# A change to a kernel

A Trainium2 kernel in raw Bass for eight cores. Each change is traced through the code before it is run; then its result is given, and at the end why.

## The inputs

From the reference program:

~~~python
kernel_name = 'mk_decoder_preln_d2_seqx_r8_25a1ff'
~~~

The reference program's inputs, by name, type and shape, before any split over the cores:

~~~text
x: float32 [16, 256, 128]
ctx_1024: float32 [16, 64, 128]
itok_BxSx64_0_2047: int32 [16, 256, 64]
mask_Bx1xSxS2_fk1: float32 [16, 1, 256, 64]
L0_attn_Wkv: float32 [128, 2048]
L0_attn_bkv: float32 [2048]
L0_attn_Wq: float32 [128, 1024]
L0_attn_bq: float32 [1024]
L0_attn_Wp: float32 [1024, 128]
L0_attn_bp: float32 [128]
L0_xattn_W_q: float32 [128, 128]
L0_xattn_W_kv_down: float32 [128, 128]
L0_xattn_W_kv_up: float32 [256, 128]
L0_xattn_W_out: float32 [128, 128]
L0_ffn_ln_scale: float32 [128]
L0_ffn_ln_bias: float32 [128]
L0_ffn_gate_w: float32 [8, 128]
L0_ffn_Wg: float32 [8, 128, 256]
L0_ffn_Wu: float32 [8, 128, 256]
L0_ffn_Wd: float32 [8, 256, 128]
L0_ffn_sWg: float32 [128, 256]
L0_ffn_sWu: float32 [128, 256]
L0_ffn_sWd: float32 [256, 128]
L1_attn_f_in_w: float32 [644, 128]
L1_attn_f_conv_w: float32 [384, 4]
L1_attn_f_conv_b: float32 [384]
L1_attn_f_dt_bias: float32 [4]
L1_attn_f_A_log: float32 [4]
L1_attn_f_Dp: float32 [4]
L1_attn_f_norm_w: float32 [256]
L1_attn_f_out_w: float32 [128, 256]
L1_attn_b_in_w: float32 [644, 128]
L1_attn_b_conv_w: float32 [384, 4]
L1_attn_b_conv_b: float32 [384]
L1_attn_b_dt_bias: float32 [4]
L1_attn_b_A_log: float32 [4]
L1_attn_b_Dp: float32 [4]
L1_attn_b_norm_w: float32 [256]
L1_attn_b_out_w: float32 [128, 256]
L1_xattn_W_q: float32 [128, 1024]
L1_xattn_W_k: float32 [128, 1024]
L1_xattn_W_v: float32 [128, 1024]
L1_xattn_W_o: float32 [1024, 128]
L1_ffn_gate_w: float32 [128, 8]
L1_ffn_gate_b: float32 [8]
L1_ffn_expert_w: float32 [8, 128, 128]
L1_ffn_expert_b: float32 [8, 128]
~~~

## The kernel

This version passes the check below. Parts that the changes do not touch are left out, as marked.

~~~python
from contextlib import ExitStack
import concourse.bass as bass
from concourse import mybir
F32 = mybir.dt.float32
F32R = mybir.dt.float32r
I32 = mybir.dt.int32
BF16 = mybir.dt.bfloat16
ALU = mybir.AluOpType
ACT = mybir.ActivationFunctionType
AX = mybir.AxisListType.X
LN_EXP = "natural_log_exp_and_others"
NCORES = 8
P = 128
BALL, S, D = 16, 256, 128
B = BALL // NCORES
U = S // P
NT = B * U
TOK = NT * P
K = 64
EPS = 1e-5
class Scope:
    def __init__(self, nc, stack, prefix, sems):
        self.nc, self.stack, self.prefix, self.sems = nc, stack, prefix, sems
    def sb(self, name, shape, dt=F32):
        return self.stack.enter_context(self.nc.sbuf_tensor(f"{self.prefix}_{name}", shape, dt))
    def ps(self, name, shape, dt=F32):
        return self.stack.enter_context(self.nc.psum_tensor(f"{self.prefix}_{name}", shape, dt))
    def sem(self, name):
        self.sems.append(self.nc.alloc_semaphore(f"{self.prefix}_{name}"))
        return self.sems[-1]
def bcast(ap, n, where):
    return ap.unsqueeze(where).to_broadcast(list(ap.shape[:where]) + [n] + list(ap.shape[where:]))
def product(pe, out, lhsT, rhs):
# ... lines 34 to 39 stand in the diff
        self.eps = m.sb("eps", [P, 1])
        self.n_counted = self.n_norms = 0
    def set_eps(self, pool):
        pool.memset(self.eps[:, :], EPS).then_inc(self.eps_ready, 1)
class Norm:
    def __init__(self, m, name, n, sems):
        self.n, self.sems = n, sems
        self.stats = m.sb(f"{name}_stats", [P, n, 6])
        self.mv = m.sb(f"{name}_mean_var", [P, n, 2])
        self.ln = m.sb(f"{name}_ln_var", [P, n])
        self.rstd = m.sb(f"{name}_rstd", [P, n])
        self.base = sems.n_counted
        sems.n_counted += 2 * n
        sems.n_norms += 1
        self.nth = sems.n_norms
    def count(self, dve, x, t):
# ... lines 56 to 60 left out
    def invert(self, act):
        if self.nth == 1:
            act.wait_ge(self.sems.eps_ready, 1)
        act.wait_ge(self.sems.counted, self.base + 2 * self.n)
        act.activation(self.ln[:, :], self.mv[:, :, 1], ACT.Ln, bias=self.sems.eps[:, 0:1]).then_inc(self.sems.inverted, 1)
        act.wait_ge(self.sems.inverted, 2 * self.nth - 1)
        act.activation(self.rstd[:, :], self.ln[:, :], ACT.Exp, scale=-0.5).then_inc(self.sems.inverted, 1)
# ... lines 68 to 71 left out
class Weights:
    def __init__(self, m, dram, groups):
        self.m, self.dram, self.groups = m, dram, groups
        self.loaded = {group: m.sem(f"{group}_loaded") for group in groups}
        self.on_chip = {n: m.sb(f"w_{n}", list(dram[n].shape), dram[n].dtype) for names in groups.values() for n in names}
    def __getitem__(self, name):
        return self.on_chip[name]
    def start(self, sp, group):
        for name in self.groups[group]:
            every = tuple(slice(None) for _ in self.dram[name].shape)
            sp.dma_start(self.on_chip[name][every], self.dram[name]).then_inc(self.loaded[group], 16)
    def wait(self, eng, group):
        eng.wait_ge(self.loaded[group], 16 * len(self.groups[group]))
def row_counter(m, w, bias):
# ... lines 86 to 135 left out
    def unpack(dve):
# ... lines 137 to 148 left out
        dve.tensor_scalar(bias[:, :, :], named, 0.0, NEVER, ALU.is_equal, ALU.mult).then_inc(counted, 1)
# ... lines 150 to 152 left out
    def finish_bias(dve):
        dve.wait_ge(logged, 1)
        dve.wait_ge(counted, 2)
        dve.tensor_tensor(bias[:, :, :], bias[:, :, :], log, ALU.add).then_inc(counted, 1)
        dve.wait_ge(counted, 3)
    return count_rows, unpack, take_logs, finish_bias
def self_attention(nc, block, stack, x, ident, w, sems, own_norm, all_norm, next_norm, bias):
    H, HD = 16, 64
    HP = H // 2
    Q = B * H
    PP = P // BALL
    NALL = S // PP
    NCH = len(all_norm)
    CT = NALL // NCH
    HT = NALL // U
    NTURN = NALL // 4
    NSTEP = HT // 2
    SCALE = 1.0 / HD**0.5
    m = Scope(nc, stack, "sa", sems)
    xall = m.sb("x_all", [P, NALL, D])
    xallT = m.sb("x_all_T", [D, NALL, P])
# ... lines 174 to 196 stand in the diff
    ps_s = [m.ps(f"ps_s{u}", [P, 512]) for u in range(2)]
    ps_x = [m.ps(f"ps_x{n}", [P, 512]) for n in range(2)]
    own_ready, own_turned, own_high, own_low = (m.sem(n) for n in ("own_ready", "own_turned", "own_high", "own_low"))
    a_mm, a_high, a_low, qbias_mm, qbias_ready = (m.sem(n) for n in ("a_mm", "a_high", "a_low", "qbias_mm", "qbias_ready"))
    crow_mm, crow_ready, q_mm, q_ready, m_mm, m_ready = (m.sem(n) for n in ("crow_mm", "crow_ready", "q_mm", "q_ready", "m_mm", "m_ready"))
# ... lines 202 to 215 stand in the diff
    def o_view(u, half, k):
        at = P * u + PP * IN * half
        return oT[:, :, :, at : at + PP * IN].rearrange("d b h (i k e) -> d k (b h) i e", k=PP // 2, e=2)[:, k, :, :, :]
    def o_bank(u, half, k):
        return psum_bank[o_banks[u][half][k]].rearrange("d (i e q) -> d q i e", e=2, q=Q)
    OWN_TILES = 5
    def normalise(eng, n, tiles, ready):
        for g in tiles:
            tile = xall[:, CT * n + g, :]
            all_norm[n].tile(eng, tile, tile, g).then_inc(ready, 1)
    @block.sync
# ... lines 227 to 234 stand in the diff
            if name not in ("own", "sa_bq"):
# ... lines 236 to 241 stand in the diff
        for n in range(NCH):
            all_norm[n].ready(pool)
# ... lines 244 to 270 stand in the diff
            if last >= OWN_TILES:
                pe.wait_ge(xn_pool, (CT - OWN_TILES) * n + last + 1 - OWN_TILES)
            if j >= 2:
                pe.wait_ge(xallT_ready, j - 1)
            else:
                pe.wait_ge(qbias_ready, 1)
# ... lines 277 to 309 stand in the diff
                    for e in range(2):
                        s2, i_all = PP // 2 * (HT * u + i) + k, HT * u + i
                        mm = pe.matmul(ps_s[u][Q * k : Q * k + Q, BALL * (2 * i + e) : BALL * (2 * i + e) + BALL],
                                       qk[:, s2, :, :, e].rearrange("d b h -> d (b h)"),
                                       xallT[:, i_all, BALL * (2 * k + e) : BALL * (2 * k + e) + BALL],
# ... lines 315 to 361 stand in the diff
                for k in range(4):
                    rows, i_u = slice(2 * BALL * k, 2 * BALL * k + 2 * BALL), IN * half + i
                    mm = pe.matmul(psum_bank[o_banks[u][half][k]][:, 2 * Q * i : 2 * Q * i + 2 * Q], xall[rows, HT * u + i_u, :],
                                   probsT[rows, u, i_u, :], start=True, stop=True)
# ... lines 366 to 371 stand in the diff
                at_bank, at = place(h)
                mm = pe.matmul(y, oT[:, b, h, P * u : P * u + P], mh[:, at_bank, at, :], start=False, stop=(n == H - 1))
            if b == B - 1:
# ... lines 375 to 380 stand in the diff
        project(0, 1)
        project(1, 0)
        project(1, 1)
    @block.scalar
    def _(act):
        act.preload_act_table_set(LN_EXP)
        own_norm.invert(act)
        act.wait_ge(own_turned, 1)
        act.activation(xnT[:, 0, :], ps_s[1][:, :], ACT.Copy).then_inc(own_high, 1)
# ... lines 390 to 456 stand in the diff
    @block.vector
    def _(dve):
        w.wait(dve, "own")
        for t in range(NT):
            own_norm.count(dve, x[:, t, :], t)
        own_norm.finish(dve)
        own_norm.ready(dve)
        for t in range(NT):
            own_norm.tile(dve, xn[:, t, :], x[:, t, :], t).then_inc(own_ready, 1)
        def statistics(n):
            dve.wait_ge(all_loaded[n], 16)
            for g in range(CT):
                all_norm[n].count(dve, xall[:, CT * n + g, :], g)
            all_norm[n].finish(dve)
        def apply(n):
            all_norm[n].ready(dve)
            normalise(dve, n, range(OWN_TILES), xn_ready)
        def split_a(n):
            dve.wait_ge(a_high, n + 1)
            dve.tensor_tensor(ah[:, 1, n, :, :], ps_o[:, n, :].rearrange("p (c d) -> p c d", d=D), ah[:, 0, n, :, :],
# ... lines 477 to 494 stand in the diff
            if u:
                dve.wait_ge(soft, 6 * u)
# ... lines 497 to 502 stand in the diff
            dve.reciprocal(rinv[:, :], rowsum[:, :]).then_inc(soft, 1)
            dve.wait_ge(soft, 6 * u + 4)
            dve.wait_ge(zeroed, 2)
            if u:
                dve.wait_ge(probsT_ready, u)
            for e in range(2):
                pick = lambda ap: ap.rearrange("p (i e) t -> p i e t", e=2)[:, :, e, :]
                dve.tensor_tensor(spread[:, :, e, e, :], pick(probs[:, :, :]),
                                  pick(bcast(rinv[:, :], BALL, 2)), ALU.mult).then_inc(soft, 1)
            dve.wait_ge(soft, 6 * u + 6)
            dve.transpose(probsT[:, u, :, :].rearrange("p i (e q) -> p i e q", e=2),
                          spread[:, :, :, :, :].rearrange("p i e f t -> p i e (f t)")).then_inc(probsT_ready, 1)
        def add(u):
            dve.wait_ge(projected, u + 1)
            some = slice(B * u, B * u + B)
            dve.tensor_tensor(x[:, some, :], x[:, some, :], psum_bank[y_bank[u]][:, 0 : B * D].rearrange("p (b d) -> p b d", b=B),
# ... lines 519 to 529 left out
class ExpertHalves:
    def __init__(self, keep, w):
        self.raw = [w["ge_wg"], w["ge_wu"]]
        _, self.experts, f = w.dram["ge_wg"].shape
# ... lines 534 to 538 left out
        self.parts = [(n, slice(e, e + 3)) for e in range(0, self.experts, 3) for n in range(2)]
# ... lines 540 to 552 left out
    def copy_high(self, act, i):
        n, some = self.parts[i]
        act.activation(self.halves[n][:, 0, some, :], self.raw[n][:, some, :], ACT.Copy).then_inc(self.high, 1)
    def subtract(self, pool, i):
        n, some = self.parts[i]
        pool.wait_ge(self.high, i + 1)
        pool.tensor_tensor(self.halves[n][:, 1, some, :], self.raw[n][:, some, :], self.halves[n][:, 0, some, :], ALU.subtract).then_inc(self.low, 1)
class CrossContext:
    H, HD = 16, 64
    HP = H // 2
    SCALE = 1.0 / HD**0.5
    def __init__(self, keep, w):
        self.w = w
        self.keyed = keep.sb("keyed", [D, B, self.H, K])
        self.valued = keep.sb("valued", [P, B, self.HP, D])
        self.mask = keep.sb("mask_scaled", [P, NT, K])
    def begin(self, m):
        self.blocks = {n: m.sb(f"{n}_blocks", [P, B, self.HP, 2, K]) for n in ("key", "value")}
# ... lines 571 to 580 left out
    def project(self, pe, which):
# ... lines 582 to 586 left out
        for c in range(self.HP):
# ... lines 588 to 591 left out
    def copy_blocks(self, act, which, half):
        act.wait_ge(self.zeroed, 2)
        act.wait_ge(self.project_mm, (2 if which == "value" else 0) + half + 1)
        for e in range(2):
            rows = slice(K * e, K * e + K)
            src = self.banks[half][rows, :].rearrange("p (c b k) -> p c b k", c=4, b=B)
            act.activation(self.blocks[which][rows, :, 4 * half : 4 * half + 4, e, :].rearrange("p b c k -> p c b k"), src,
                           ACT.Copy).then_inc(self.block_ready, 1)
    def fold(self, pe, j):
# ... lines 601 to 608 left out
        else:
            b, half = (j - 4) // 2, (j - 4) % 2
            for i in range(4):
                c = 4 * half + i
# ... lines 613 to 615 left out
    def copy_folded(self, act, j):
        act.wait_ge(self.fold_mm, j + 1)
        bank = self.banks[j % 2]
        if j < 4:
            op = act.activation(self.keyed[:, :, 4 * j : 4 * j + 4, :].rearrange("p b (c e) k -> p c b (e k)", c=2),
                                bank[:, :].rearrange("p (c b k) -> p c b k", c=2, b=B), ACT.Copy, scale=self.SCALE)
        else:
            b, half = (j - 4) // 2, (j - 4) % 2
            op = act.activation(self.valued[:, b, 4 * half : 4 * half + 4, :], bank[:, :].rearrange("p (c d) -> p c d", d=D), ACT.Copy)
        op.then_inc(self.folded, 1)
def gathered_attention(nc, block, stack, x, ident, w, sems, norm, next_norm, bias, halves, cross):
    H, HD = 16, 8
    HP, VW = H // 2, 2 * (HD + 1)
    SCALE = 1.0 / HD**0.5
    HK = H * K
# ... lines 631 to 633 left out
    keys = m.sb("keys", [P, B, H, K])
    vals = m.sb("vals", [P, B, HP, VW])
    xn = m.sb("xn", [P, B, U, D])
    xnT = m.sb("xnT", [P, B, U * P])
    qT = m.sb("qT", [P, B, U * P])
    logits = m.sb("logits", [P, 2, H, K])
    rowmax = m.sb("rowmax", [P, 2, H])
    shifted = m.sb("shifted", [P, 2, H, K])
    probs = m.sb("probs", [P, 2, HK])
    probsT = m.sb("probsT", [P, 2, HP, P])
    rinv = m.sb("rinv", [P, 2, HP, 2])
    o = m.sb("o", [P, U, D])
    oT = m.sb("oT", [P, U, P])
    ps_s = m.ps("ps_s", [P, H, K])
    ps_p = m.ps("ps_p", [P, HP, P])
    ps_m = m.ps("ps_m", [P, 512])
    ps_o = m.ps("ps_o", [P, 512])
# ... lines 651 to 653 left out
    ps_q = [ps_m[:, 0 : U * P], ps_o[:, 0 : U * P]]
    ctx_mm, ctx_ready, key_mm, key_ready = (m.sem(n) for n in ("ctx_mm", "ctx_ready", "key_mm", "key_ready"))
    val_mm, val_ready, keys_ready, ones_ready = (m.sem(n) for n in ("val_mm", "val_ready", "keys_ready", "ones_ready"))
    xn_ready, xn_turned, xnT_ready, q_mm, qT_ready = (m.sem(n) for n in ("xn_ready", "xn_turned", "xnT_ready", "q_mm", "qT_ready"))
    scored, logits_ready, max_ready, shifted_ready = (m.sem(n) for n in ("scored", "logits_ready", "max_ready", "shifted_ready"))
# ... lines 659 to 663 left out
    def _(pool):
        w.wait(pool, "ga")
        w.wait(pool, "ge")
        for h2 in range(2):
            col = vals[:, :, :, h2 * (HD + 1) + HD].rearrange("p b c -> p (b c)")
            pool.tensor_copy(col, bcast(pmask[:, h2], B * HP, 1)).then_inc(ones_ready, 1)
        cross.zero(pool)
        pool.wait_ge(key_ready, 1)
        for b in range(B):
            pool.tensor_tensor(keys[:, b, :, :], bcast(kT[:, b, :], H, 1), bcast(hmask[:, :], K, 2), ALU.mult).then_inc(keys_ready, 1)
# ... lines 674 to 677 left out
    def _(pe):
# ... lines 679 to 686 left out
        halves.gate_bias(pe, ps_o)
        def turn_x(b):
            pe.wait_ge(xn_ready, U * b + U)
            if b:
                pe.wait_ge(xnT_ready, b)
            for u in range(U):
                mm = pe.transpose(ps_p[:, 4 * b + u, :], xn[:, b, u, :], ident[:, :])
            mm.then_inc(xn_turned, 1)
        def queries(b):
            pe.wait_ge(xnT_ready, b + 1)
            if b:
                pe.wait_ge(halves.gbias_ready, 1)
            pe.matmul(ps_q[b], w["ga_qT"][:, :], xnT[:, b, :], start=True, stop=True).then_inc(q_mm, 1)
        def scores(n):
            b, u = n // U, n % U
            if n:
                pe.wait_ge(logits_ready, n)
            else:
                pe.wait_ge(val_ready, 1)
                pe.wait_ge(ones_ready, 2)
            if u == 0:
                pe.wait_ge(qT_ready, b + 1)
                pe.wait_ge(keys_ready, b + 1)
            for half in range(2):
                mm = pe.matmul(ps_s[:, 8 * half : 8 * half + 8, :], qT[:, b, P * u : P * u + P], keys[:, b, 8 * half : 8 * half + 8, :],
                               start=True, stop=True)
            mm.then_inc(scored, 1)
        def turn_probs(n):
# ... lines 715 to 717 left out
            for c in range(HP):
                mm = pe.transpose(ps_p[:, c, :], probs[:, n % 2, P * c : P * c + P], ident[:, :])
                if c % 4 == 3:
                    mm.then_inc(probs_turned, 1)
        def attend(n):
# ... lines 723 to 725 left out
            for c in range(HP):
                mm = pe.matmul(ps_o[:, VW * c : VW * c + VW], probsT[:, n % 2, c, :], vals[:, n // U, c, :], start=True, stop=True)
            mm.then_inc(attended, 1)
        def turn_o(b):
            pe.wait_ge(o_ready, U * b + U)
            if b:
                pe.wait_ge(x_out, b)
            for u in range(U):
                mm = pe.transpose(ps_m[:, P * u : P * u + P], o[:, u, :], ident[:, :])
            mm.then_inc(o_turned, 1)
        def project(b):
            pe.wait_ge(oT_ready, b + 1)
            for u in range(U):
                mm = pe.matmul(ps_m[:, 256 + P * u : 256 + P * u + P], oT[:, u, :], w["ga_outT"][:, :], start=True, stop=True)
            mm.then_inc(projected, 1)
        for b in range(B):
            turn_x(b)
            queries(b)
        scores(0)
        cross.project(pe, "value")
        scores(1)
        cross.fold(pe, 0)
        turn_probs(0)
        scores(2)
# ... lines 750 to 752 left out
        scores(3)
# ... lines 754 to 769 left out
    def _(act):
        act.wait_ge(ctx_mm, 1)
        for e in range(2):
            act.activation(cT[:, :, e, :], ps_m[:, 0 : B * K].rearrange("p (b k) -> p b k", b=B), ACT.Copy).then_inc(ctx_ready, 1)
        act.wait_ge(key_mm, 1)
        act.activation(kT[:, :, :], ps_s[:, 0:B, :], ACT.Copy).then_inc(key_ready, 1)
        norm.invert(act)
        w.wait(act, "ge")
        halves.copy_high(act, 0)
        for b in range(B):
            act.wait_ge(xn_turned, b + 1)
            act.activation(xnT[:, b, :].rearrange("p (u q) -> p u q", u=U), ps_p[:, 4 * b : 4 * b + U, :], ACT.Copy).then_inc(xnT_ready, 1)
            act.wait_ge(q_mm, b + 1)
            act.activation(qT[:, b, :], ps_q[b], ACT.Copy, scale=SCALE).then_inc(qT_ready, 1)
        for half in range(2):
            cross.copy_blocks(act, "key", half)
        halves.copy_high(act, 1)
        for half in range(2):
            cross.copy_blocks(act, "value", half)
        def exp(n):
# ... lines 790 to 792 left out
            act.activation(probs[:, n % 2, :], shifted[:, n % 2, :, :].rearrange("p h k -> p (h k)"), ACT.Exp).then_inc(exp_ready, 1)
        def copy_probs(n):
            if n >= 2:
                act.wait_ge(attended, n - 1)
            for half in range(2):
                act.wait_ge(probs_turned, 2 * n + half + 1)
                act.activation(probsT[:, n % 2, 4 * half : 4 * half + 4, :], ps_p[:, 4 * half : 4 * half + 4, :], ACT.Copy).then_inc(probsT_ready, 1)
        def copy_o(b):
            act.wait_ge(o_turned, b + 1)
            act.activation(oT[:, :, :], ps_m[:, 0:256].rearrange("p (u q) -> p u q", u=U), ACT.Copy).then_inc(oT_ready, 1)
# ... lines 803 to 816 left out
        copy_o(0)
# ... lines 818 to 822 left out
        copy_o(1)
        cross.copy_folded(act, 7)
    @block.vector
    def _(dve):
# ... lines 827 to 830 left out
        for b in range(B):
            for u in range(U):
                norm.tile(dve, xn[:, b, u, :], x[:, B * u + b, :], B * u + b).then_inc(xn_ready, 1)
        halves.copy_gate_bias(dve, ps_o)
        dve.wait_ge(val_mm, 1)
        dst = vals[:, :, :, :].rearrange("p b c (e w) -> p (b c) e w", e=2)[:, :, :, 0:HD]
        src = ps_v.rearrange("p b (c e d) -> p (b c) e d", e=2, d=HD)
        dve.tensor_tensor(dst, src, bcast(bcast(pmask[:, :], HD, 2), B * HP, 1), ALU.mult).then_inc(val_ready, 1)
        def shift(n):
            b, u = n // U, n % U
            dve.wait_ge(scored, n + 1)
# ... lines 842 to 844 left out
            dve.tensor_tensor(logits[:, n % 2, :, :], ps_s[:, :, :], bcast(bias[:, B * u + b, :], H, 1), ALU.add).then_inc(logits_ready, 1)
            dve.wait_ge(logits_ready, n + 1)
            dve.tensor_reduce(rowmax[:, n % 2, :], logits[:, n % 2, :, :], AX, ALU.max).then_inc(max_ready, 1)
            dve.wait_ge(max_ready, n + 1)
            dve.tensor_tensor(shifted[:, n % 2, :, :], logits[:, n % 2, :, :], bcast(rowmax[:, n % 2, :], K, 2),
                              ALU.subtract).then_inc(shifted_ready, 1)
        def divide(n):
            u = n % U
            dve.wait_ge(attended, n + 1)
            if n >= U:
                dve.wait_ge(o_turned, n // U)
            out = ps_o[:, 0 : HP * VW].rearrange("p (c e w) -> p c e w", c=HP, e=2)
            dve.reciprocal(rinv[:, n % 2, :, :], out[:, :, :, HD]).then_inc(rinv_ready, 1)
            dve.wait_ge(rinv_ready, n + 1)
            dve.tensor_tensor(o[:, u, :].rearrange("p (c e d) -> p c e d", c=HP, e=2), out[:, :, :, 0:HD],
                              bcast(rinv[:, n % 2, :, :], HD, 3), ALU.mult).then_inc(o_ready, 1)
        def add(b):
            dve.wait_ge(projected, b + 1)
            view = x[:, :, :].rearrange("p (u b) d -> p u b d", u=U)[:, :, b, :]
            dve.tensor_tensor(view, view, ps_m[:, 256:512].rearrange("p (u d) -> p u d", u=U), ALU.add).then_inc(x_out, 1)
            dve.wait_ge(x_out, b + 1)
            for u in range(U):
# ... lines 867 to 877 left out
def gated_experts(nc, block, stack, x, ident, w, sems, norm, next_norm, halves):
# ... lines 879 to 887 left out
    xnT = m.sb("xnT", [D, TOK])
# ... lines 889 to 897 left out
    xn_ready, xn_turned = m.sem("xn_ready"), m.sem("xn_turned")
# ... lines 899 to 902 left out
    def _(pe):
# ... lines 904 to 906 left out
        mm.then_inc(xn_turned, 1)
        pe.wait_ge(xnT_ready, 1)
        for t in range(NT):
            mm = pe.matmul(ps_l[:, E * t : E * t + E], xnT[:, P * t : P * t + P], gateS[:, :], start=True, stop=True)
        mm.then_inc(logits_mm, 1)
        pe.wait_ge(xT_low, 1)
        def up(e, c):
# ... lines 914 to 916 left out
            for raw, bank in zip((wgs, wus), ps_u[c]):
                product(pe, bank[:, :], lambda half: raw[:, half, e, P * c : P * c + P], lambda half: xT[:, half, :]).then_inc(up_mm, 1)
# ... lines 919 to 934 left out
    def _(act):
        norm.invert(act)
# ... lines 937 to 940 left out
        act.wait_ge(xn_turned, 1)
        act.activation(xnT[:, :], ps_u[0][0][:, :], ACT.Copy).then_inc(xnT_ready, 1)
        act.activation(xT[:, 0, :], ps_u[0][0][:, :], ACT.Copy).then_inc(xT_high, 1)
# ... lines 944 to 953 left out
    def _(dve):
# ... lines 955 to 965 left out
        dve.tensor_tensor(xT[:, 1, :], xnT[:, :], xT[:, 0, :], ALU.subtract).then_inc(xT_low, 1)
# ... lines 967 to 1042 left out
INNER, STATE, TAPS, HEADS = 256, 64, 4, 4
HEADDIM = INNER // HEADS
CONV = INNER + 2 * STATE
def state_space(nc, block, stack, x, ident, w, sems, norm, next_norm):
# ... lines 1047 to 1053 left out
    xnT = m.sb("xnT", [D, TOK])
    pad = m.sb("padded", [P, DIRS, CH, B, S + TAPS - 1])
    acc = m.sb("convolved", [P, DIRS, CH, B, S])
    xs = m.sb("xs", [P, DIRS, CH, B, S])
# ... lines 1058 to 1060 left out
    sc = m.sb("scores", [P, DIRS, NT, P])
# ... lines 1062 to 1083 left out
    padded, xn_ready, xn_turned, xnT_ready = (m.sem(n) for n in ("padded", "xn_ready", "xn_turned", "xnT_ready"))
# ... lines 1085 to 1098 left out
    hole = lambda d: S if d else 0
# ... lines 1100 to 1104 left out
    def tile(v, q):
        d, b = v // B, v % B
        return d, U * b + (1 - q if d else q)
    @block.gpsimd
    def _(pool):
# ... lines 1110 to 1134 left out
    def _(pe):
# ... lines 1136 to 1139 left out
        mm.then_inc(xn_turned, 1)
        pe.wait_ge(xnT_ready, 1)
        def project(d):
            win = w[f"{dirs[d]}_in"]
            for c in range(CH):
# ... lines 1145 to 1147 left out
                pe.matmul(ps_in[c][:, :], win[:, INNER + P * c : INNER + P * c + P], xnT[:, :], start=True, stop=True).then_inc(in_mm, 1)
            for g in range(NT):
                if d and g % 2 == 0:
                    pe.wait_ge(z_ready, 2 * (d - 1) + g // 2 + 1)
                mm = pe.matmul(ps_z[g // 2][:, INNER * (g % 2) : INNER * (g % 2) + INNER], xnT[:, P * g : P * g + P], win[:, 0:INNER], start=True, stop=True)
                if g % 2:
                    mm.then_inc(z_mm, 1)
        def project_dt():
            for g in range(NT):
                mm = pe.matmul(ps_dt[:, DIRS * HEADS * g : DIRS * HEADS * (g + 1)], xnT[:, P * g : P * g + P], w["ss_dt_in"][:, :], start=True, stop=True)
# ... lines 1158 to 1163 left out
        def turn_features(d, g):
# ... lines 1165 to 1167 left out
            for c in range(CH):
                mm = pe.transpose(ps_turned[d][g % 2][:, P * c : P * c + P], xs[:, d, c, g // U, P * (g % U) : P * (g % U) + P], ident[:, :])
# ... lines 1170 to 1267 left out
    def _(act):
        norm.invert(act)
        act.wait_ge(xn_turned, 1)
        act.activation(xnT[:, :], banks[7][:, :], ACT.Copy).then_inc(xnT_ready, 1)
# ... lines 1272 to 1276 left out
        act.activation(small[:, 4, :, :, :], small[:, 3, :, :, :], ACT.Ln, bias=1.0).then_inc(a_sem, 1)
        act.preload_act_table(ACT.Silu)
        act.wait_ge(padded, DIRS)
        def copy_projections(d):
            for c in range(CH):
                act.wait_ge(in_mm, CH * d + c + 1)
                act.activation(pad[:, d, c, :, first(d) : first(d) + S], ps_in[c][:, :].rearrange("p (b s) -> p b s", b=B), ACT.Copy).then_inc(in_ready, 1)
                act.activation(acc[:, d, c, :, :], ps_in[c][:, :].rearrange("p (b s) -> p b s", b=B), ACT.Identity,
                               scale=conv_w(d)[:, c, TAPS - 1 : TAPS], bias=conv_b(d)[:, c : c + 1]).then_inc(own_tap, 1)
# ... lines 1286 to 1291 left out
        def copy_c(d):
            act.wait_ge(c_mm, d + 1)
            act.activation(cs[:, d, :], ps_c[:, :], ACT.Copy).then_inc(c_ready, 1)
        def copy_turned(d, g):
            act.wait_ge(turned_in, NT * d + g + 1)
            act.activation(xb[:, d, g, :], ps_turned[d][g % 2][:, 0 : INNER + STATE], ACT.Copy).then_inc(xb_ready, 1)
# ... lines 1298 to 1319 left out
        def copy_state(v):
# ... lines 1321 to 1323 left out
            act.activation(st[:, :], ps_s[0:STATE, 0:INNER], ACT.Copy).then_inc(state_ready, 1)
        def square(v, q):
# ... lines 1326 to 1332 left out
            act.activation(yT[:, q, :, :], ps_t[q][:, 0:INNER].rearrange("p (c j) -> p c j", c=2), ACT.Copy).then_inc(yT_ready, 1)
        def copy_out(v, q):
            d, g = tile(v, q)
            act.wait_ge(out_mm, 2 * v + q + 1)
            act.activation(y_out[:, d, g, :], ps_t[q][:, INNER : INNER + D], ACT.Copy).then_inc(out_ready, 1)
# ... lines 1338 to 1364 left out
    def _(dve):
# ... lines 1366 to 1371 left out
        def convolve(d):
            for c in range(CH):
                dve.wait_ge(in_ready, CH * d + c + 1)
                dve.wait_ge(own_tap, CH * d + c + 1)
                for n in range(TAPS - 1):
                    at = TAPS - 1 - n if d else n
# ... lines 1378 to 1477 left out
class ThresholdExperts:
# ... lines 1479 to 1481 left out
    def __init__(self, m, x, ident, w, norms, small, large):
# ... lines 1483 to 1487 left out
        self.xnT = m.sb("te_xnT", [D, NT, P])
# ... lines 1489 to 1493 left out
        self.xn_ready, self.xn_turned, self.xnT_ready = (m.sem(f"te_{n}") for n in ("xn_ready", "xn_turned", "xnT_ready"))
# ... lines 1495 to 1499 left out
    def some(self, g):
        return slice(self.G * g, self.G * g + self.G)
    def store(self, sp, out_dram, stored):
        for t in range(NT):
            sp.wait_ge(self.x_out, t + 1)
            sp.dma_start(out_dram[:, t, :], self.x[:, t, :]).then_inc(stored, 16)
        sp.wait_ge(stored, 16 * NT)
    def turn(self, pe, g):
# ... lines 1508 to 1510 left out
        mm.then_inc(self.xn_turned, 1)
# ... lines 1512 to 1532 left out
    def invert(self, act, g):
        self.norms[g].invert(act)
    def copy_turned(self, act, g):
        act.wait_ge(self.xn_turned, g + 1)
        act.activation(self.xnT[:, self.some(g), :], self.ps_t[g][:, 0 : self.G * P].rearrange("p (t q) -> p t q", q=P), ACT.Copy).then_inc(self.xnT_ready, 1)
    def exp(self, act, g):
        act.wait_ge(self.gated, self.STEPS * g + 3)
        act.activation(self.gt[:, 2, self.some(g), :], self.gt[:, 1, self.some(g), :], ACT.Exp).then_inc(self.gate_exp, 1)
    def copy_weights(self, act, g):
        act.wait_ge(self.turned, g + 1)
        act.activation(self.wT[:, self.some(g), :], self.ps_l[g][0 : self.E, P : P + self.G * P].rearrange("p (t q) -> p t q", q=P), ACT.Copy).then_inc(self.wT_ready, 1)
    def statistics(self, dve, g):
        self.norms[g].finish(dve)
# ... lines 1546 to 1549 left out
    def gate(self, dve, g):
# ... lines 1551 to 1575 left out
        dve.tensor_tensor(self.weight[:, self.some(g), :], gt(4), bcast(gs(5), E, 2), ALU.mult).then_inc(gated, 1)
# ... lines 1577 to 1598 left out
def cross_attention(nc, block, stack, x, ident, w, sems, norm, next_norms, cross, out_dram, stored):
    H, HP = cross.H, cross.HP
    m = Scope(nc, stack, "xa", sems)
    xn = m.sb("xn", [P, NT, D])
    xnT = m.sb("xnT", [D, NT, P])
    rowmax = m.sb("rowmax", [P, 2, H])
    shifted = m.sb("shifted", [P, 2, H, K])
    probs = m.sb("probs", [P, 2, H, K])
    rowsum = m.sb("rowsum", [P, 2, H])
    rinv = m.sb("rinv", [P, 2, H])
    normed = m.sb("normed", [P, 2, H * K])
    probsT = m.sb("probsT", [P, HP, P])
# ... lines 1611 to 1614 left out
    xn_ready, xn_turned, xnT_ready = (m.sem(n) for n in ("xn_ready", "xn_turned", "xnT_ready"))
    scored, max_ready, shifted_ready = (m.sem(n) for n in ("scored", "max_ready", "shifted_ready"))
# ... lines 1617 to 1630 left out
    def _(pool):
# ... lines 1632 to 1634 left out
    def _(pe):
# ... lines 1636 to 1640 left out
        def scores(n):
            for half in range(2):
                mm = pe.matmul(ps_s[n % 2][:, 8 * half : 8 * half + 8, :], xnT[:, n, :], cross.keyed[:, n % B, 8 * half : 8 * half + 8, :],
                               start=False, stop=True)
            mm.then_inc(scored, 1)
# ... lines 1646 to 1665 left out
        mm.then_inc(xn_turned, 1)
# ... lines 1667 to 1689 left out
    def _(act):
        norm.invert(act)
        act.wait_ge(xn_turned, 1)
        act.activation(xnT[:, :, :], ps_y[0][:, :].rearrange("p (t q) -> p t q", t=NT), ACT.Copy).then_inc(xnT_ready, 1)
        def exp(n):
# ... lines 1695 to 1697 left out
            act.activation(probs[:, n % 2, :, :], shifted[:, n % 2, :, :], ACT.Exp).then_inc(exp_ready, 1)
        def copy_probs(n):
            if n:
                act.wait_ge(attended, n)
            for half in range(2):
                act.wait_ge(probs_turned, 2 * n + half + 1)
                act.activation(probsT[:, 4 * half : 4 * half + 4, :], ps_a[half], ACT.Copy).then_inc(probsT_ready, 1)
# ... lines 1705 to 1720 left out
    def _(dve):
# ... lines 1722 to 1725 left out
        def shift(n):
            i = n % 2
            dve.wait_ge(scored, n + 1)
            if n >= 2:
                dve.wait_ge(exp_ready, n - 1)
            dve.tensor_reduce(rowmax[:, i, :], ps_s[i][:, :, :], AX, ALU.max).then_inc(max_ready, 1)
            dve.wait_ge(max_ready, n + 1)
            dve.tensor_tensor(shifted[:, i, :, :], ps_s[i][:, :, :], bcast(rowmax[:, i, :], K, 2), ALU.subtract).then_inc(shifted_ready, 1)
        def invert(n):
            i = n % 2
            dve.wait_ge(exp_ready, n + 1)
            if n >= 2:
                dve.wait_ge(rinv_ready, n - 1)
                dve.wait_ge(normed_ready, n - 1)
            dve.tensor_reduce(rowsum[:, i, :], probs[:, i, :, :], AX, ALU.add).then_inc(summed, 1)
            dve.wait_ge(summed, n + 1)
            dve.reciprocal(rinv[:, i, :], rowsum[:, i, :]).then_inc(rinv_ready, 1)
# ... lines 1743 to 1773 left out
    def _(sp):
# ... lines 1775 to 1787 left out
def decoder(nc, dram, out_dram):
    sems = []
    with ExitStack() as stack:
# ... lines 1791 to 1796 left out
        all_norm = [Norm(m, f"all{n}", S * BALL // P // 4, norm_sems) for n in range(4)]
# ... lines 1798 to 1808 left out
        bias = m.sb("row_bias", [P, NT, K])
# ... lines 1810 to 1820 left out
def kernel(**inp):
# ... lines 1822 to 1878 left out
    dram = {n: nc.dram_tensor(f"in_{n}", v.shape, mybir.dt.from_np(v.dtype), kind="ExternalInput").ap() for n, v in maps[0].items()}
# ... lines 1880 to 1884 left out
~~~

## The check

Each version is built for the chip and then run in the instruction-level simulator with its race detector on. The run must end, and the outputs must be finite and agree with the reference within bounds. A version can fail by a data race, a semaphore race, a deadlock, NaN or inf, wrong values, a read of memory that it has not written, or a refusal by the build. The simulator fills memory that was never written with NaN and refuses most reads of bytes that still belong to an earlier tile.

## Change 1, to the kernel above

~~~diff
--- before.py
+++ after.py
@@ -34,6 +34,9 @@
     for n, (a, b) in enumerate(((0, 1), (1, 0), (0, 0))):
         mm = pe.matmul(out, lhsT(a), rhs(b), start=(n == 0), stop=(n == 2))
     return mm
+def keep_busy(pe, out, operand, n):
+    for _ in range(n):
+        pe.matmul(out, operand, operand, start=True, stop=True)
 class NormSems:
     def __init__(self, m):
         self.counted, self.inverted, self.eps_ready = m.sem("counted"), m.sem("inverted"), m.sem("eps_ready")
@@ -174,23 +177,24 @@
     xn = m.sb("xn", [P, NT, D])
     qbias = m.sb("q_bias", [D, H])
     one = m.sb("one", [1, P])
+    idle = m.sb("idle_operand", [P, P])
     crow = m.sb("const_row", [1, D])
     qk = m.sb("queries", [D, S // 2, B, H, 2])
     spread = m.sb("spread", [P, HT, 2, 2, BALL])
     oT = qk[:, :, :, :, :].rearrange("d s b h e -> d (s b h e)").rearrange("d (b h s) -> d b h s", b=B, h=H)
     count_rows, unpack_counts, take_logs, finish_bias = row_counter(m, w, bias)
+    probsT = m.sb("probsT", [P, U, HT, 2 * Q])
+    shifted = m.sb("shifted", [P, 2 * HT, BALL])
+    probs = m.sb("probs", [P, 2 * HT, BALL])
+    rowmax = m.sb("rowmax", [P, 2 * HT])
+    rowsum = m.sb("rowsum", [P, 2 * HT])
+    rinv = m.sb("rinv", [P, 2 * HT])
     with ExitStack() as until_queries:
         early = Scope(nc, until_queries, "sa", sems)
         wqT, wkT = early.sb("wqT", [P, HP, D]), early.sb("wkT", [P, HP, D])
         xnT = early.sb("xnT", [D, 2, NT * P], F32R)
         ah = early.sb("a_halves", [D, 2, 4, 4, D], F32R)
     mh = m.sb("m_heads", [D, 4, 4, D])
-    probsT = m.sb("probsT", [P, U, HT, 2 * Q])
-    shifted = m.sb("shifted", [P, 2 * HT, BALL])
-    probs = m.sb("probs", [P, 2 * HT, BALL])
-    rowmax = m.sb("rowmax", [P, 2 * HT])
-    rowsum = m.sb("rowsum", [P, 2 * HT])
-    rinv = m.sb("rinv", [P, 2 * HT])
     HALVES = 2
     IN = HT // HALVES
     ps_o = m.ps("ps_o", [P, 4, 512])
@@ -202,14 +206,19 @@
     xn_ready, xn_pool, xn_turned, xallT_ready, zeroed = (m.sem(n) for n in ("xn_ready", "xn_pool", "xn_turned", "xallT_ready", "zeroed"))
     scored, soft, exp_ready, probsT_ready = (m.sem(n) for n in ("scored", "soft", "exp_ready", "probsT_ready"))
     attended, o_copied, projected, x_out = (m.sem(n) for n in ("attended", "o_copied", "projected", "x_out"))
-    qk_loaded = m.sem("qk_loaded")
+    idle_ready, xallT_late = m.sem("idle_ready"), m.sem("xallT_late")
+    qk_loaded = [m.sem(f"qk_loaded{n}") for n in range(2)]
     all_loaded = [m.sem(f"x_all_loaded{n}") for n in range(NCH)]
     psum_bank = [ps_o[:, n, :] for n in range(4)] + [ps_s[0][:, :], ps_s[1][:, :], ps_x[0][:, :], ps_x[1][:, :]]
     o_banks = [[(0, 1, 2, 3), (6, 7, 4, 0)], [(2, 3, 4, 5), (6, 7, 0, 2)]]
     y_bank = [1, 3]
-    q_banks = [[4, 5, 4, 5] + [0, 1, 4, 5] * 3, [0, 1, 5, 2] * 4]
+    Q_BANKS = ((4, 5, 0, 1), (0, 1, 2))
+    M_BANKS = (3, 5)
+    CROW_BANK = 3
     def q_bank(u, n):
-        return psum_bank[q_banks[u][n]]
+        return psum_bank[Q_BANKS[u][n % len(Q_BANKS[u])]]
+    def m_bank(n):
+        return psum_bank[M_BANKS[n % 2]]
     def place(h):
         return 2 * (h // 2 // 4) + h % 2, h // 2 % 4
     heads = sorted(range(H), key=place)
@@ -227,8 +236,10 @@
     def _(sp):
         w.start(sp, "own")
         w.start(sp, "sa_bq")
-        sp.dma_start(wqT[:, :, :], w.dram["sa_wqT"]).then_inc(qk_loaded, 16)
-        sp.dma_start(wkT[:, :, :], w.dram["sa_wkT"]).then_inc(qk_loaded, 16)
+        for n in range(2):
+            half = slice(HP // 2 * n, HP // 2 * n + HP // 2)
+            sp.dma_start(wqT[:, half, :], w.dram["sa_wqT"][:, half, :]).then_inc(qk_loaded[n], 16)
+            sp.dma_start(wkT[:, half, :], w.dram["sa_wkT"][:, half, :]).then_inc(qk_loaded[n], 16)
         for n in range(NCH):
             sp.dma_start(xall[:, CT * n : CT * n + CT, :], w.dram["x_all"][:, CT * n : CT * n + CT, :]).then_inc(all_loaded[n], 16)
         for name in w.groups:
@@ -236,6 +247,7 @@
                 w.start(sp, name)
     @block.gpsimd
     def _(pool):
+        pool.memset(idle[:, :], 0.0).then_inc(idle_ready, 1)
         own_norm.sems.set_eps(pool)
         pool.memset(one[:, :], 1.0).then_inc(zeroed, 1)
         pool.memset(spread[:, :, :, :, :], 0.0).then_inc(zeroed, 1)
@@ -244,27 +256,31 @@
             normalise(pool, n, range(OWN_TILES, CT), xn_pool)
     @block.tensor
     def _(pe):
+        pe.wait_ge(idle_ready, 1)
+        keep_busy(pe, ps_x[1][:, 0:P], idle[:, :], 14)
         w.wait(pe, "own")
         pe.wait_ge(own_ready, NT)
         for t in range(NT):
             mm = pe.transpose(ps_s[1][:, P * t : P * t + P], xn[:, t, :], ident[:, :])
         mm.then_inc(own_turned, 1)
+        keep_busy(pe, ps_x[1][:, 0:P], idle[:, :], 4)
         w.wait(pe, "sa_bq")
         bq = w["sa_bq"]
-        pe.wait_ge(qk_loaded, 32)
         def fold_queries(n):
             for h in heads[4 * n : 4 * n + 4]:
                 r, c = HD * (h % 2), h // 2
                 bank, at = place(h)
                 mm = pe.matmul(ps_o[:, bank, P * at : P * at + P], wqT[r : r + HD, c, :], wkT[r : r + HD, c, :], start=True, stop=True)
             mm.then_inc(a_mm, 1)
+        pe.wait_ge(qk_loaded[0], 32)
         fold_queries(0)
         fold_queries(1)
+        pe.wait_ge(qk_loaded[1], 32)
+        fold_queries(2)
+        fold_queries(3)
         for c in range(HP):
             mm = pe.matmul(ps_x[0][:, 2 * c : 2 * c + 2], wkT[:, c, :], bq[:, c, :], start=True, stop=True)
         mm.then_inc(qbias_mm, 1)
-        fold_queries(2)
-        fold_queries(3)
         def turn(j):
             n, last = 4 * j // CT, (4 * j + 3) % CT
             pe.wait_ge(xn_ready, OWN_TILES * n + min(OWN_TILES, last + 1))
@@ -277,33 +293,41 @@
             for g in range(4):
                 mm = pe.transpose(ps_x[j % 2][:, P * g : P * g + P], xall[:, 4 * j + g, :], ident[:, :])
             mm.then_inc(xn_turned, 1)
-        def queries(u, n):
-            at_bank, at = place(heads[n])
-            pe.wait_ge(a_low, 4 if u else max(at_bank + 1, 2 if n >= 4 else 1))
-            if u:
-                pe.wait_ge(q_ready, H + n - 3 if n >= 4 else H)
-            elif n >= 2:
-                pe.wait_ge(q_ready, n - 1 if n < 8 else n - 3)
-            product(pe, q_bank(u, n)[:, 0 : B * P], lambda half: ah[:, half, at_bank, at, :],
-                    lambda half: xnT[:, half, B * P * u : B * P * u + B * P]).then_inc(q_mm, 1)
+        def queries(u, some):
+            for n in some:
+                at_bank, at = place(heads[n])
+                back = len(Q_BANKS[u])
+                pe.wait_ge(a_low, at_bank + 1 if u == 0 else 4)
+                if u == 0 and n in (2, 3):
+                    pe.wait_ge(a_low, n - 1)
+                elif n >= back:
+                    pe.wait_ge(q_ready, H * u + n - back + 1)
+                elif u:
+                    pe.wait_ge(q_ready, H)
+                product(pe, q_bank(u, n)[:, 0 : B * P], lambda half: ah[:, half, at_bank, at, :],
+                        lambda half: xnT[:, half, B * P * u : B * P * u + B * P]).then_inc(q_mm, 1)
         wvT, wp, bv, bp = w["sa_wvT"], w["sa_wp"], w["sa_bv"], w["sa_bp"]
         def fold_values(n):
             if n == 0:
                 w.wait(pe, "sa_vp")
+                pe.wait_ge(a_low, 4)
+            if n == 1:
+                pe.wait_ge(q_ready, H)
             if n >= 2:
                 pe.wait_ge(m_ready, n - 1)
             for i in range(4 * n, 4 * n + 4):
                 h = heads[i]
                 r, c = HD * (h % 2), h // 2
                 at_bank, at = place(h)
-                mm = pe.matmul(ps_o[:, 3 * (n % 2), P * at : P * at + P], wvT[r : r + HD, c, :], wp[r : r + HD, c, :], start=True, stop=True)
+                mm = pe.matmul(m_bank(n)[:, P * at : P * at + P], wvT[r : r + HD, c, :], wp[r : r + HD, c, :], start=True, stop=True)
             mm.then_inc(m_mm, 1)
         def fold_bias():
             pe.wait_ge(zeroed, 1)
-            pe.wait_ge(xallT_ready, NTURN)
+            pe.wait_ge(o_copied, 4)
+            row = psum_bank[CROW_BANK][0:1, 0:D]
             for c in range(HP):
-                pe.matmul(ps_x[0][0:1, 0:D], bv[:, c : c + 1], wp[:, c, :], start=(c == 0), stop=False)
-            pe.matmul(ps_x[0][0:1, 0:D], one[:, 0:1], bp[:, :], start=False, stop=True).then_inc(crow_mm, 1)
+                pe.matmul(row, bv[:, c : c + 1], wp[:, c, :], start=(c == 0), stop=False)
+            pe.matmul(row, one[:, 0:1], bp[:, :], start=False, stop=True).then_inc(crow_mm, 1)
         def scores(u, some):
             for i in some:
                 for k in range(4):
@@ -315,47 +339,41 @@
                                        start=True, stop=True, skip_group_check=True)
             return mm
         pe.wait_ge(own_low, 1)
-        for n in range(8):
-            queries(0, n)
+        queries(0, range(8))
         turn(0)
         turn(1)
-        for n in range(8, H):
-            queries(0, n)
+        queries(0, range(8, H))
         turn(2)
         turn(3)
-        for n in range(4):
-            queries(1, n)
-        pe.wait_ge(xallT_ready, 2)
-        for n in range(4, 8):
-            queries(1, n)
-            scores(0, [2 * n - 8, 2 * n - 7])
+        queries(1, range(3))
+        fold_values(0)
+        fold_values(1)
+        pe.wait_ge(xallT_ready, 4)
+        scores(0, range(4))
+        for n in range(3):
+            queries(1, [3 + n])
+            mm = scores(0, range(4 * n + 4, 4 * n + 8))
+        mm.then_inc(scored, 1)
         turn(4)
         turn(5)
-        pe.wait_ge(xallT_ready, 4)
-        for n in range(8, H):
-            queries(1, n)
-            mm = scores(0, [n])
-        mm.then_inc(scored, 1)
+        queries(1, range(6, 8))
+        fold_values(2)
+        queries(1, range(8, 10))
         turn(6)
         turn(7)
+        fold_values(3)
+        queries(1, range(10, H))
         pe.wait_ge(q_ready, U * H)
-        fold_values(0)
-        pe.wait_ge(xallT_ready, 6)
-        scores(1, range(4))
-        fold_values(1)
-        scores(1, range(4, 8))
-        fold_values(2)
-        pe.wait_ge(xallT_ready, NTURN)
-        scores(1, range(8, 12))
-        fold_values(3)
-        scores(1, range(12, HT)).then_inc(scored, 1)
-        fold_bias()
+        pe.wait_ge(m_ready, 4)
+        pe.wait_ge(xallT_ready, NTURN - 2)
+        pe.wait_ge(xallT_late, 2)
+        scores(1, range(HT)).then_inc(scored, 1)
         def attend(u, half):
             if half == 0:
                 pe.wait_ge(probsT_ready, u + 1)
-                if u == 0:
-                    pe.wait_ge(m_ready, 4)
+                if u:
                     pe.wait_ge(crow_ready, 1)
+                    pe.wait_ge(o_copied, 7)
             else:
                 pe.wait_ge(o_copied, 8 * u + 1)
             for i in range(IN):
@@ -366,6 +384,7 @@
             mm.then_inc(attended, 1)
         def project(u, b):
             pe.wait_ge(o_copied, 2 * 4 * (u + 1))
+            pe.wait_ge(crow_ready, 1)
             y = psum_bank[y_bank[u]][:, D * b : D * b + D]
             pe.matmul(y, one[:, :], crow[:, :], start=True, stop=False)
             for n, h in enumerate(heads):
@@ -375,6 +394,7 @@
                 mm.then_inc(projected, 1)
         attend(0, 0)
         attend(0, 1)
+        fold_bias()
         project(0, 0)
         attend(1, 0)
         attend(1, 1)
@@ -390,67 +410,53 @@
         def copy_a(n):
             act.wait_ge(a_mm, n + 1)
             act.activation(ah[:, 0, n, :, :], ps_o[:, n, :].rearrange("p (c d) -> p c d", d=D), ACT.Copy).then_inc(a_high, 1)
-        copy_a(0)
-        copy_a(1)
+        for n in range(4):
+            copy_a(n)
+        all_norm[0].invert(act)
         act.wait_ge(qbias_mm, 1)
         act.activation(qbias[:, :], ps_x[0][:, 0:H], ACT.Copy).then_inc(qbias_ready, 1)
-        copy_a(2)
-        copy_a(3)
         act.wait_ge(qbias_ready, 1)
-        all_norm[0].invert(act)
-        def copy_queries(u, n):
-            h = heads[n]
-            act.wait_ge(q_mm, H * u + n + 1)
-            act.activation(qk[:, S // 4 * u : S // 4 * u + S // 4, :, h, :].rearrange("d s b e -> d b s e"),
-                           q_bank(u, n)[:, 0 : B * P].rearrange("d (b s e) -> d b s e", b=B, e=2),
-                           ACT.Identity, bias=qbias[:, h : h + 1]).then_inc(q_ready, 1)
+        def copy_queries(u, some):
+            for n in some:
+                h = heads[n]
+                act.wait_ge(q_mm, H * u + n + 1)
+                act.activation(qk[:, S // 4 * u : S // 4 * u + S // 4, :, h, :].rearrange("d s b e -> d b s e"),
+                               q_bank(u, n)[:, 0 : B * P].rearrange("d (b s e) -> d b s e", b=B, e=2),
+                               ACT.Identity, bias=qbias[:, h : h + 1]).then_inc(q_ready, 1)
         def copy_turned(j):
             act.wait_ge(xn_turned, j + 1)
             act.activation(xallT[:, 4 * j : 4 * j + 4, :], ps_x[j % 2][:, :].rearrange("p (i t) -> p i t", t=P),
                            ACT.Copy).then_inc(xallT_ready, 1)
-        def copy_values(n):
-            act.wait_ge(m_mm, n + 1)
-            act.activation(mh[:, n, :, :], ps_o[:, 3 * (n % 2), :].rearrange("p (c d) -> p c d", d=D), ACT.Copy).then_inc(m_ready, 1)
         def soften(u):
             act.wait_ge(soft, 6 * u + 2)
             act.activation(probs[:, :, :], shifted[:, :, :], ACT.Exp, scale=SCALE).then_inc(exp_ready, 1)
-        for n in range(8):
-            copy_queries(0, n)
+        copy_queries(0, range(6))
+        all_norm[1].invert(act)
+        copy_queries(0, range(6, 8))
         copy_turned(0)
         copy_turned(1)
-        for n in range(8, 12):
-            copy_queries(0, n)
-        all_norm[1].invert(act)
-        for n in range(12, H):
-            copy_queries(0, n)
+        copy_queries(0, range(8, 10))
+        all_norm[2].invert(act)
+        copy_queries(0, range(10, 15))
+        all_norm[3].invert(act)
+        copy_queries(0, range(15, H))
         copy_turned(2)
         copy_turned(3)
-        for n in range(4):
-            copy_queries(1, n)
-        all_norm[2].invert(act)
-        for n in range(4, 8):
-            copy_queries(1, n)
+        copy_queries(1, range(6))
         copy_turned(4)
         copy_turned(5)
-        for n in range(8, 12):
-            copy_queries(1, n)
-        all_norm[3].invert(act)
-        for n in range(12, H):
-            copy_queries(1, n)
-        copy_turned(6)
-        copy_turned(7)
+        copy_queries(1, range(6, 8))
         soften(0)
-        for n in range(4):
-            copy_values(n)
-        act.wait_ge(crow_mm, 1)
-        act.activation(crow[:, :], ps_x[0][0:1, 0:D], ACT.Copy).then_inc(crow_ready, 1)
+        copy_queries(1, range(8, H))
         def copy_o(u, half):
             act.wait_ge(attended, 2 * u + half + 1)
             for k in range(4):
                 act.activation(o_view(u, half, k), o_bank(u, half, k), ACT.Copy).then_inc(o_copied, 1)
+        copy_o(0, 0)
         soften(1)
-        copy_o(0, 0)
         copy_o(0, 1)
+        act.wait_ge(crow_mm, 1)
+        act.activation(crow[:, :], psum_bank[CROW_BANK][0:1, 0:D], ACT.Copy).then_inc(crow_ready, 1)
         copy_o(1, 0)
         copy_o(1, 1)
         take_logs(act)
@@ -477,18 +483,28 @@
                               ALU.subtract).then_inc(a_low, 1)
         dve.wait_ge(own_high, 1)
         dve.tensor_tensor(xnT[:, 1, :], ps_s[1][:, :], xnT[:, 0, :], ALU.subtract).then_inc(own_low, 1)
-        statistics(0)
+        def copy_values(n):
+            dve.wait_ge(m_mm, n + 1)
+            dve.tensor_copy(mh[:, n, :, :], m_bank(n).rearrange("p (c d) -> p c d", d=D)).then_inc(m_ready, 1)
+        def copy_turned(j):
+            dve.wait_ge(xn_turned, j + 1)
+            dve.tensor_copy(xallT[:, 4 * j : 4 * j + 4, :], ps_x[j % 2][:, :].rearrange("p (i t) -> p i t", t=P)).then_inc(xallT_late, 1)
         split_a(0)
         split_a(1)
+        statistics(0)
+        split_a(2)
+        split_a(3)
         apply(0)
         statistics(1)
-        split_a(2)
-        split_a(3)
+        statistics(2)
         apply(1)
-        statistics(2)
+        statistics(3)
         apply(2)
-        statistics(3)
+        copy_values(0)
+        copy_values(1)
         apply(3)
+        copy_turned(NTURN - 2)
+        copy_turned(NTURN - 1)
         def softmax(u):
             dve.wait_ge(scored, u + 1)
             logits = ps_s[u][:, :].rearrange("p (g t) -> p g t", t=BALL)
@@ -497,6 +513,9 @@
             dve.tensor_reduce(rowmax[:, :], logits, AX, ALU.max).then_inc(soft, 1)
             dve.wait_ge(soft, 6 * u + 1)
             dve.tensor_tensor(shifted[:, :, :], logits, bcast(rowmax[:, :], BALL, 2), ALU.subtract).then_inc(soft, 1)
+            if u == 0:
+                copy_values(2)
+                copy_values(3)
             dve.wait_ge(exp_ready, u + 1)
             dve.tensor_reduce(rowsum[:, :], probs[:, :, :], AX, ALU.add).then_inc(soft, 1)
             dve.wait_ge(soft, 6 * u + 3)
~~~

### Trace

1. Hunks in order.
 - `keep_busy`: new helper, n plain matmuls into one output.
 - Allocation: `idle` added; `probsT`, `shifted`, `probs`, `rowmax`, `rowsum`, `rinv` move above the `until_queries` block; `mh` stays below it.
 - Semaphores and banks: `idle_ready`, `xallT_late`, two `qk_loaded`; `Q_BANKS` (4,5,0,1) and (0,1,2), `M_BANKS` (3,5), `CROW_BANK` 3.
 - sync: wqT and wkT loaded in halves. Pool: memset of `idle`.
 - PE: two `keep_busy` calls, fold order, `queries`, `fold_values`, `fold_bias`, main order, `attend` and `project` waits.
 - ACT: new order; `copy_values` leaves it; turns 6 and 7 leave it; `copy_o(0,0)` precedes `soften(1)`.
 - DVE: new order; `copy_values` and `copy_turned(6)`, `(7)` added.

2. Constants: H=16, HP=8, HT=16, NTURN=8, CT=8, Q=32. Banks 0-3 are `ps_o`, 4 and 5 `ps_s`, 6 and 7 `ps_x`. `heads` is 0,2,4,6 (at_bank 0), 1,3,5,7 (1), 8,10,12,14 (2), 9,11,13,15 (3).

3. What does `mh` now overlay? The early buffers are wqT 8·128·4 = 4096 B, wkT 4096 B, xnT 4096 B, ah 16384 B. `mh` is 4·4·128·4 = 8192 B, so stacked allocation puts it exactly over wqT and wkT. The writer is DVE `copy_values(0)` after `m_mm` 1. The last readers are `fold_queries(3)` and the qbias matmuls, ahead of `fold_values(0)` on PE, where matmuls complete in program order. PE also waited on both `qk_loaded` values of 32. xnT and ah, still read by later queries, are not under `mh`, and the moved softmax buffers overlay nothing early. All four n slices of `mh` are written. Ordered.

4. Space: about 12.4 KiB for the moved buffers plus 512 B for `idle` are added to this phase. Its printed tiles (x_all 16, x_all_T 16, qk 32, spread 4, softmax 12.4, early 28 KiB and small ones) come near 111 KiB. Persistent weights are in left-out lines, so the total cannot be formed. The same holds for the semaphore count, which rises by three.

5. Who writes `idle`? Pool, with `idle_ready`, waited by PE first. `keep_busy` writes bank 7, which nobody reads before `turn(1)`; that is a later PE write in the same queue, read after `xn_turned` 2. No reader collides. The operands are [128,128] fp32 in SBUF and the output 128 columns: legal.

6. Weight halves: folds 0 and 1 use c = 0..3, which is half 0, after `qk_loaded[0]` 32. Folds 2 and 3 use c = 4..7 and qbias all c, after `qk_loaded[1]` 32. Each wait is the full total of its two DMAs, so no partial count passes.

7. `queries(0, n)`: n=0 bank 4, a_low 1. n=1 bank 5: the own transposes there are read by ACT and DVE, closed by `own_low` 1. n=2 bank 0 waits a_low 1 (split_a(0) done); n=3 bank 1 waits a_low 2. n=4 waits q_ready 1, bank 4 copied; n=10 waits 7, bank 0 last used by n=6; n=15 waits 12, n=11 copied. For ah, n=8 waits a_low 3 and n=12 waits 4. Correct.

8. `queries(1, n)`: n=0..2 wait q_ready 16 and a_low 4, covering banks 0 and 1 from u=0 and bank 2 from split_a(2). n=3 waits 17, n=9 waits 23, n=15 waits 29: always the copy of n-3. Correct.

9. `fold_values`: n=0 bank 3 after a_low 4, past the last reader split_a(3). n=1 bank 5 after q_ready 16, past query 13. n=2 waits m_ready 1, n=3 waits m_ready 2. Could scores(1) overwrite bank 5 before `copy_values(3)` reads it? `pe.wait_ge(m_ready, 4)` stands first. Scores(0) writes bank 4, whose last query is copied by q_ready 16.

10. scores(0) reads qk s2 0..63, complete at q_ready 16; ACT meanwhile writes 64..127, disjoint. It reads xallT groups 0..15, with xallT_ready 4. scores(1) reads groups 16..31: xallT_ready 6 covers turns 4 and 5, xallT_late 2 covers 6 and 7, and q_ready 32 the queries. oT aliases all of qk, but `copy_o(0,0)` waits attended 1, behind scores(1) on PE.

11. Turns: j=6 waits xallT_ready 5, j=7 waits 6; ACT makes exactly six such copies. DVE waits xn_turned 7 for bank 6 and 8 for bank 7. While it reads bank 6, PE writes bank 7. xn_ready for j=7 is 20, xn_pool 12, both reachable.

12. Deadlock, first part. DVE does split 0,1, statistics 0, split 2,3, apply 0. ACT runs copy_a 0..3 and then invert 0, fed by statistics(0). PE query 10 waits q_ready 7, which needs invert 1, hence statistics(1), after apply(0) only. invert 2 (before copy 10) needs statistics(2), before apply(1). invert 3 (before copy 15) needs statistics(3), before apply(2). None of these DVE steps waits on a PE count directly; through ACT, apply(1) waits for queries 0 to 5 and apply(2) for queries 0 to 9 and turns 0 and 1, and these need nothing later than apply(0) from DVE. The shared `counted` rises in the same norm order, and ACT inverts in that order.

13. Deadlock, second part. DVE `copy_values(0)` follows apply(2). PE reaches `fold_values(0)` through turns 2 and 3, needing apply(1). `copy_values(1)` needs q_ready 16, which ACT reaches as in step 12. apply(3) has its invert already. `copy_turned(6)` on DVE needs PE turn(6), behind queries(1,8) and (1,9) with q_ready 22 and 23. ACT supplies those before `soften(0)`, since copies 6 and 7 precede it. Turn(6) needs xn_ready 19 from apply(3), earlier on DVE. No cycle.

14. softmax(0): DVE increments soft to 2, then waits m_mm 3 and 4. PE fold 2 preceded turn(6), and fold 3 follows turn(7) with m_ready 2 already met. ACT soften(0) needs only soft 2. PE query 11 waits q_ready 25, after soften(0): reachable. So m_ready reaches 4 and PE passes into scores(1).

15. Attend: attend(0,0) uses banks 0..3, freed by q_ready 32 and m_ready 4. attend(0,1) uses 6,7 (xallT waits), 4 (softmax(0) done, probsT_ready 1), 0 (o_copied 1). `fold_bias` uses bank 3 after o_copied 4, the last copy of (0,0). ACT does `copy_o(0,0)` before soften(1), so that wait needs only attended 1. project(0,0) waits o_copied 8 and crow_ready 1, and uses bank 1.

16. attend(1,0): banks 2,3,4,5. o_copied 7 frees bank 4 (third copy of half 1), crow_ready frees bank 3, probsT_ready 2 closes the softmax reads of 5. attend(1,1) waits o_copied 9: banks 6,7,0 by 8, bank 2 by 9. Bank 1 stays for project(0,1); project(1,·) uses bank 3 after o_copied 16. soften(1) waits soft 8 from softmax(1), which needs scored 2, earlier on PE. No cycle.

17. Accumulation: the Trainium skill on PSUM says a starting matmul clears the bits of the whole bank. Every product and the crow group run without another group in their bank; project's b=1 start comes after b=0 is complete. The score matmuls do not accumulate. Values hold.

18. New DVE copies read PSUM fp32 and write SBUF fp32, one PSUM input each: legal. The riskiest new access is the early write of `mh` over wqT and wkT, closed by `m_mm` behind the folds on PE; next is bank 5 shared by fold and scores, closed by m_ready 4. What stays open is only the unformable SBUF and semaphore totals. The forecast is a pass.

Verdict before the run: it passes the check (chance of passing: 86 in 100).

### Result

The version passed the check. It also gave the right result on a Trainium2 chip.

## Why change 1 passed

A near version read memory that it had not written, or went out of bounds:

~~~text
RuntimeError: Attempt to read data for sbuf tensor sa_idle_operand (id: 125) accessed memory that's potentially conflicting with
  - sa_xnT (line 25, 
~~~

From that version to this one (the hunks that bear on the fault; 4 others are left out):

~~~diff
--- before.py
+++ after.py
@@ -178,4 +178,5 @@
     qbias = m.sb("q_bias", [D, H])
     one = m.sb("one", [1, P])
+    idle = m.sb("idle_operand", [P, P])
     crow = m.sb("const_row", [1, D])
     qk = m.sb("queries", [D, S // 2, B, H, 2])
@@ -183,4 +184,10 @@
     oT = qk[:, :, :, :, :].rearrange("d s b h e -> d (s b h e)").rearrange("d (b h s) -> d b h s", b=B, h=H)
     count_rows, unpack_counts, take_logs, finish_bias = row_counter(m, w, bias)
+    probsT = m.sb("probsT", [P, U, HT, 2 * Q])
+    shifted = m.sb("shifted", [P, 2 * HT, BALL])
+    probs = m.sb("probs", [P, 2 * HT, BALL])
+    rowmax = m.sb("rowmax", [P, 2 * HT])
+    rowsum = m.sb("rowsum", [P, 2 * HT])
+    rinv = m.sb("rinv", [P, 2 * HT])
     with ExitStack() as until_queries:
         early = Scope(nc, until_queries, "sa", sems)
@@ -189,11 +196,4 @@
         ah = early.sb("a_halves", [D, 2, 4, 4, D], F32R)
     mh = m.sb("m_heads", [D, 4, 4, D])
-    idle = m.sb("idle_operand", [P, P])
-    probsT = m.sb("probsT", [P, U, HT, 2 * Q])
-    shifted = m.sb("shifted", [P, 2 * HT, BALL])
-    probs = m.sb("probs", [P, 2 * HT, BALL])
-    rowmax = m.sb("rowmax", [P, 2 * HT])
-    rowsum = m.sb("rowsum", [P, 2 * HT])
-    rinv = m.sb("rinv", [P, 2 * HT])
     HALVES = 2
     IN = HT // HALVES
~~~

The riskiest point is where `idle` stands. In this version `idle = m.sb("idle_operand", [P, P])` comes before `with ExitStack() as until_queries`, so it has bytes of its own.

In the near version it followed `mh`, after that stack had closed. `mh` takes 4·4·128·4 = 8192 B, exactly `wqT` plus `wkT` (4096 B each), so the 512 B of `idle` fell on the start of `xnT`.

PE signals `mm.then_inc(own_turned, 1)` and then runs `keep_busy(pe, ps_x[1][:, 0:P], idle[:, :], 4)`. That same count releases ACT, which writes `xnT[:, 0, :]`. Nothing orders the idle reads before that write. The message names the pair `sa_idle_operand` and `sa_xnT`; that the read is one of these four matmuls is likely, not printed. The rule that the simulator refuses most reads of bytes that still belong to another tensor comes from the message and the check; the overlay comes from the allocation order in the code.

The near version also placed `probsT` and the other softmax buffers over `xnT` and `ah`, which the later `queries(1, ...)` still read beside softmax(0). That conflict was not run. Placing them above the stack removes it. `mh` still overlays `wqT` and `wkT`, closed by `dve.wait_ge(m_mm, n + 1)` behind the folds on PE.

The trace in hindsight. The forecast was right. Steps 3 and 5 carry it, but only in part. Step 3 computed the overlay and found `mh` exactly over the two weight tiles and the softmax buffers clear of the early ones. Step 5 checked who writes `idle` and which bank it feeds, but did not ask whether its bytes stay its own; the allocation line before the early stack closes that. The last step then named `mh` as the riskiest access, while the near run broke on `idle`. The result settles the doubt of step 4: the SBUF and semaphore totals fit. Apart from those totals, the deadlock steps 12 and 13 rest on the left-out bodies of `Norm.count`, `finish`, `ready` and `tile`, whose waits are not printed; the passing run agrees with what they assume.

To carry over. When a kernel adds a buffer beside a nested allocation scope, work out which closed-scope tensors its bytes would cover, and check that its first and last use are ordered against their reads and writes.
